# A change to a kernel

A Trainium2 kernel in raw Bass. Each change is traced through the code before it is run; then its result is given, and at the end why.

## The inputs

The reference program's inputs, by name, type and shape:

~~~text
x: float32 [6250, 256]
src: int32 [200000]
dst: int32 [200000]
L0_gnn_W: float32 [512, 256]
L0_gnn_b: float32 [256]
L0_mix_W_qkv: float32 [256, 768]
L0_mix_b_qkv: float32 [768]
L0_mix_W_out: float32 [256, 256]
L0_mix_b_out: float32 [256]
L0_ffn_router_w: float32 [8, 256]
L0_ffn_w1: float32 [8, 682, 256]
L0_ffn_w2: float32 [8, 256, 682]
L0_ffn_w3: float32 [8, 682, 256]
~~~

## The kernel

This version passes the check below. Parts that the changes do not touch are left out, as marked.

~~~python
import concourse.bass as bass
from concourse import mybir
from contextlib import ExitStack
P = 128
F32 = mybir.dt.float32
F16 = mybir.dt.float16
I32 = mybir.dt.int32
U32 = mybir.dt.uint32
ALU = mybir.AluOpType
ACT = mybir.ActivationFunctionType
AX = mybir.AxisListType
RMAX = bass.bass_isa.ReduceOp.max
NODES = 6250
C = 256
KC = C // P
TILES = -(-NODES // P)
NPAD = TILES * P
LAST = NODES - (TILES - 1) * P
EDGES = 200000
ET = -(-EDGES // P)
W = 34
WG = 4
GROUPS = -(-W // WG)
RG = 3
ETW = ET + W + 1
EJ = -(-ET // P)
EXP = 8
HID = 682
FULL = HID // P
HT_FULL = EXP * FULL
REST = HID - FULL * P
HT = HT_FULL + -(-EXP * REST // P)
HPAD = HT * P
MAIN = FULL * P
BT = 4
NB = BT * P
NODE_GROUPS = -(-TILES // BT)
FULL_GROUPS = TILES // BT
UNITS = KC * HT
LOADS = 8
LCOL = UNITS * P // LOADS
XS = 1024.0
TROW = 64
EPS_LN, EPS_DIV, EPS_NORM = 1e-5, 1e-7, 1e-12
TINY = 1e-30
RSQRT_MAGIC = float(0x5F3759DF)
REGION = -(-NODES // P) * P + P
BLOCKS = (2 * NODES + EXP * (P - 1)) // P
SPARE = BLOCKS - -(-2 * NODES // P)
XROWS = EXP * REGION + SPARE * P
XROW = 544
GATES_AT, ID_AT = 2 * C, 2 * C + 2 * EXP
HALF = 3 * P
KT = FULL + 1
W1W3 = 2 * KC * 2 * HID
WEXP = W1W3 + 2 * KT * C
CHUNKS = 2 * KC * EXP // 2 + EXP + 1
STORED = 1
RING = 4
EDGE_ROWS = EJ * P
EDGE = 16
MARKS = P // EDGE
PER = EJ * MARKS
STARTS = PER * P
LAST_START = STARTS - MARKS
SPAN = 2 * TILES
PAIRS = P // 2
PCH = -(-TILES * PAIRS // P)
HALVES = (13, PCH - 13)
NOWHERE = 8191
OH = 8
GI = PAIRS // OH
AD = 2 * TILES
XW = 2 * C + 2
ROUND_AT = (2, 3, 10, 11, 12, 13)
ROUNDS = len(ROUND_AT)
STEPS = BT * GI
def some(n):
    return not (isinstance(n, int) and n == 0)
def rest_pieces(e):
    out, r, end = [], e * REST, (e + 1) * REST
    while r < end:
        n = min(P - r % P, end - r)
        out.append((r - e * REST, n, HT_FULL + r // P, r % P))
        r += n
    return out
def chunk_dmas(c):
    if c < 2 * KC * EXP // 2:
        return 2
    if c < CHUNKS - 1:
        return 1
    return sum(len(rest_pieces(e)) for e in range(EXP))
def chunk_count(c):
    return 16 * sum(chunk_dmas(k) for k in range(c + 1) if k % 4 == c % 4)
def chunk_weight(c):
    return c // EXP if c < 2 * EXP else 2
def tiles_in(g):
    return BT if not isinstance(g, int) else min(BT, TILES - BT * g)
def gnn_mix_moe(nc, x, srcT, dstT, dst_rows, Wg, bg, Wq, Wk, WvT, bq, bk, bv, Wo, bo, rwT, wT, outT):
    with ExitStack() as ctx:
        def sem(name):
            return ctx.enter_context(nc.semaphore(name))
        def sems(name, n):
            return [sem(f"{name}_{i}") for i in range(n)]
        def dram(name, shape, dt=F32):
            return nc.dram_tensor(name, shape, dt).ap()
        XH = dram("xn_split", (NPAD, 2 * C), F16)
        XT = dram("xn_cols", (NPAD, C))
        XD = dram("routed", (XROWS, XROW // 2), I32)
        ACC = dram("summed", (NPAD + P, C))
        WD = dram("w_split", (EXP * P, WEXP), F16)
        MARK = dram("edge_marks", (P, PER))
        EDGES_AT = dram("edge_windows", (STARTS, P), I32)
        def at(name, shape, dt, where):
            return nc.alloc_sbuf_tensor_at(name, shape, dt, offset=origin + where)
        origin = (nc.sbuf_base + 31) // 32 * 32
        ctx.enter_context(nc.sbuf_tensor("arena", [P, 213760 // 4], F32))
        wexp = at("wexp", [P, EXP, WEXP], F16, 0)
        wst = at("wst", [P, 4 * LCOL], F32, 0)
        xin_t = at("xin", [P, BT, BT, C], F32, 22016)
        xtb_t = at("xtb", [P, 2, BT, C], F32, 38400)
        xhb_t = at("xhb", [P, 2, BT, 2 * C], F16, 46592)
        drow_t = at("drow", [P, EJ, P], I32, 54784)
        by_tile_t = at("by_tile", [P, 2, TILES, EJ], F32, 61440)
        marks = at("marks", [P, PCH, PER], F32, 54784)
        found = at("found", [P, PCH * P], I32, 54784)
        rng_t = at("ranges", [P, 560], F32, 70080)
        wsp = at("wsp", [P, 2, 2 * 2 * HID], F16, 22016)
        adj = at("adj", [P, 2, TILES, P], F16, 34112)
        count = at("count", [P, P + AD], F16, 59200)
        hot = at("hot", [P, 2, OH, P + AD], F16, 62816)
        key_b = at("key_b", [P, PCH * P], F16, 73248)
        key_a = at("key_a", [P, PCH * P], F16, 73248 + 6400)
        xres = at("xres", [P, TILES, XW], F16, 86048)
        GROUP = EXP * 2 * WEXP
        xt = at("xt", [P, 2, BT, C], F32, GROUP)
        xnt = at("xnt", [P, 2, BT, C], F32, GROUP + 8192)
        neigh = at("neigh", [P, 2, BT, C], F32, GROUP + 16384)
        query = at("query", [P, BT, C], F32, GROUP + 24576)
        turned = at("turned", [P, BT, C], F32, GROUP + 28672)
        graph = at("graph", [P, BT, C], F32, GROUP + 32768)
        x2 = at("x2", [P, BT, C], F32, GROUP + 36864)
        xrow = at("xrow", [P, 2, BT, XROW], F16, GROUP + 40960)
        comb = at("comb", [P, EJ * P + P], I32, GROUP + 16384)
        src_rows = at("src_rows", [P, EJ * P], F32, GROUP + 16384)
        src_f = at("src_f", [P, EJ * P], F32, GROUP + 28672)
        mine_b = at("mine_b", [P, HALVES[0] * P], F16, GROUP + 28672)
        mine_a = at("mine_a", [P, HALVES[0] * P], F16, GROUP + 28672 + 3328)
        src_i = at("src_i", [P, ETW], I32, GROUP + 40960)
        src_n = at("src_n", [P, EJ * P], I32, GROUP + 40960)
        late_b = at("late_b", [P, HALVES[1] * P], F16, 54784)
        late_a = at("late_a", [P, HALVES[1] * P], F16, 54784 + 3200)
        near = at("near", [P, HALVES[0] * P], F32, GROUP + 40960)
        part = at("part", [P, HALVES[0] * P], F32, GROUP + 16384)
        xb = at("xb", [P, RING, XROW], F16, GROUP + 8192)
        xbt = at("xbt", [P, 2, 2 * C], F16, GROUP + 8192 + 4352)
        sig = at("sig", [P, HID], F32, GROUP + 16384)
        hid = at("hid", [P, KT * P], F32, GROUP + 16384 + 2752)
        yb = at("yb", [P, 2, C], F32, GROUP + 24576)
        hh = at("hh", [P, 2, 2, KT, P], F16, GROUP + 32768)
        sums_in = at("sums_in", [P, 2, 2, BT, C], F32, GROUP)
        outs = at("outs", [P, 2, KC, NB], F32, GROUP + 16384)
        FIXED = GROUP + 50688
# ... lines 164 to 171 left out
        ident = at("ident", [P, P], F32, FIXED + 13376)
        ident_h = at("ident_h", [P, P], F16, FIXED + 13888)
        before = at("before", [P, P], F32, FIXED + 14144)
        ones = at("ones", [P, P], F32, FIXED + 14656)
        padrow = at("padrow", [P, XROW], F16, FIXED + 15168)
        lane = at("lane", [P, P], F16, FIXED + 16256)
        SMALL = FIXED + 16512
        mark = at("mark", [P, PER], F32, SMALL)
        pair0 = at("pair0", [P, PCH], F32, SMALL + 416)
        pgrp = at("pgrp", [P, PCH], F32, SMALL + 544)
        pidx = at("pidx", [P, PCH], I32, SMALL + 672)
        base = at("base", [P, TILES], F32, SMALL + 864)
        nodeid = at("nodeid", [P, BT * NODE_GROUPS], I32, SMALL + 1088)
        tab = at("tab", [P, 3, TROW], I32, SMALL + 1312)
        erow = at("erow", [P, 2 * C + 2], F16, SMALL + 2080)
        ehot = at("ehot", [P, P], F16, SMALL + 3136)
        esrc = at("esrc", [P, 1], I32, SMALL + 3392)
        edst = at("edst", [P, 1], I32, SMALL + 3424)
# ... lines 190 to 216 left out
        two = at("two", [P, 2, BT], F32, SMALL + 6528)
# ... lines 218 to 226 left out
        def tiles4(a):
            return a.rearrange("p (t c) -> p t c", c=C)
# ... lines 229 to 247 left out
        bank = [ctx.enter_context(nc.psum_tensor(f"bank{i}", [P, 512], F32)) for i in range(8)]
        PQ, PT, PR, AG, AB = bank[0:2], bank[2:4], bank[4], bank[5], bank[6:8]
# ... lines 250 to 299 left out
        s_wvo = sem("s_wvo")
        s_wvc = sem("s_wvc")
        s_kxs = sem("s_kxs")
        s_mp = sem("s_mp")
        s_mix = sem("s_mix")
        s_whi = sem("s_whi")
        s_wlo = sem("s_wlo")
        s_wz = sem("s_wz")
        s_ready = sem("s_ready")
        s_mark = sem("s_mark")
        s_src_f = sem("s_src_f")
        s_round = sem("s_round")
        s_round_out = sem("s_round_out")
        s_comb = sem("s_comb")
        s_pidx = sem("s_pidx")
        s_pstart = sem("s_pstart")
        s_keys = sem("s_keys")
        s_hot = sem("s_hot")
        s_used = sem("s_used")
        s_adj = sem("s_adj")
        s_agg = sem("s_agg")
        s_nei = sem("s_nei")
        s_pool = sem("s_pool")
        s_sp = sem("s_sp")
        s_xs = sem("s_xs")
        s_xh = sem("s_xh")
        s_xd = sem("s_xd")
        s_query_psum = sem("s_query_psum")
        s_neigh_psum = sem("s_neigh_psum")
        s_query = sem("s_query")
        s_neigh_t = sem("s_neigh_t")
        s_square = sem("s_square")
        s_query_norm = sem("s_query_norm")
        s_graph_psum = sem("s_graph_psum")
        s_value_psum = sem("s_value_psum")
        s_value = sem("s_value")
        s_square_psum = sem("s_square_psum")
# ... lines 337 to 365 left out
        block = ctx.enter_context(nc.Block())
        ds = bass.ds
        def rows_of(t, first, n):
            return t[ds(first * P, n * P), :].rearrange("(t p) c -> p t c", p=P)
        def raw(c):
            n, k = divmod(c, 2 * KC * EXP // 2)
            if n == 0:
                return wst[:, (c % 4) * LCOL:(c % 4) * LCOL + 2 * HID].rearrange("p (e j) -> p e j", j=HID)
            if c < CHUNKS - 1:
                return wst[:, (c % 4) * LCOL:(c % 4) * LCOL + FULL * C]
            return wst[:, 0:EXP * C].rearrange("p (e j) -> p e j", j=C)
        def split(c):
            if c < 2 * KC * EXP // 2:
                a = wsp[:, c % 2, :].rearrange("p (e h j) -> p h e j", h=2, j=HID)
                return a[:, 0, :, :], a[:, 1, :, :]
            if c < CHUNKS - 1:
                return wsp[:, c % 2, 0:FULL * C], wsp[:, c % 2, FULL * C:2 * FULL * C]
            a = wsp[:, :, :].rearrange("p a n -> p (a n)")[:, 0:2 * EXP * C].rearrange("p (h e j) -> p h e j", h=2, j=C)
            return a[:, 0, :, :], a[:, 1, :, :]
        def pairs(n):
            return [(i, range(2 * i, min(2 * i + 2, n))) for i in range((n + 1) // 2)]
        def first_weight(n, c, h, first):
            return ((n * KC + c) * 2 + h) * HID + first
        def last_weight(h, k):
            return W1W3 + (h * KT + k) * C
        def rounds_before(s):
            return sum(at_ < s for at_ in ROUND_AT)
        def round_banks(s):
            return bank[2 + 2 * ((s - 1) % 2)], bank[3 + 2 * ((s - 1) % 2)]
        def key_tiles(r):
            half, which = divmod(r - 2, 2)
            tiles = ((mine_a, mine_b), (late_a, late_b))[half][which]
            return tiles, (key_a, key_b)[which], HALVES[0] * P * half, HALVES[half]
        def first_pass(step):
            for s in range(NODE_GROUPS + 2):
                step(s, s % BT, {i: tiles_in(s + i) if 0 <= s + i < NODE_GROUPS else 0 for i in range(-2, 3)})
        def node_groups(engine, body):
            with engine.Fori(0, (FULL_GROUPS - 2) // 2) as turn:
                for par in range(2):
                    body(2 * turn + par, par, STEPS)
            for g in range((FULL_GROUPS - 2) // 2 * 2, NODE_GROUPS):
                left = TILES - BT * (g + 1)
                body(g, g % 2, GI * max(0, min(BT, left)))
        def blocks(engine, body):
            for k in range(RING):
                body(k, k)
            with engine.Fori(1, BLOCKS // RING) as turn:
                for k in range(RING):
                    body(RING * turn + k, k)
            for i in range(BLOCKS // RING * RING, BLOCKS):
                body(i, i % RING)
        @block.sync
        def _(sp):
            def load_group(g, k):
                if not (isinstance(g, int) and g < BT):
                    sp.wait_ge(s_kx, BT * (g - BT) + BT)
                    sp.sem_inc(s_sp, 1)
                    sp.wait_ge(s_lnl, g - BT + 1)
                sp.dma_start(xin[k], rows_of(x, BT * g, BT)).then_inc(s_x[k], 16)
            def load_weights(c):
                if c >= 4:
                    sp.wait_ge(s_wm, c - 3)
                n, k = divmod(c, LOADS)
                sp.dma_start(wst[:, (c % 4) * LCOL:(c % 4 + 1) * LCOL], wT[n, :, k * LCOL:(k + 1) * LCOL]).then_inc(s_w[c % 4], 16)
# ... lines 430 to 441 left out
            for dst_, src_ in ((bq_b, bq), (bg_b, bg)):
                sp.dma_start(dst_[:, :], src_.broadcast_to((P, C))).then_inc(s_wld, 16)
            for k in range(KC):
                sp.dma_start(bv_s[:, k:k + 1], bv[k * P:(k + 1) * P, :]).then_inc(s_wld, 16)
# ... lines 446 to 473 left out
            def load_nodes(g, par):
                n = tiles_in(g)
                if not isinstance(g, int) or g > 1:
                    sp.wait_ge(s_norm2, g - 1)
                    sp.sem_inc(s_sp, 1)
                    sp.wait_ge(s_value_psum, g - 1)
                    sp.sem_inc(s_sp, 1)
                    sp.wait_ge(s_x1st[par], 8 * (g - par))
                sp.dma_start(xt[:, par, 0:n, :], rows_of(x, BT * g, n)).then_inc(s_tile[par], 16)
                sp.dma_start(xnt[:, par, 0:n, :], rows_of(XT, BT * g, n)).then_inc(s_tile[par], 16)
# ... lines 484 to 502 left out
            def store_split(c):
# ... lines 504 to 516 left out
                else:
                    for h, part in enumerate(split(c)):
                        first = last_weight(h, FULL)
                        sp.dma_start(to[:, :, first:first + C], part).then_inc(s_wst[c % 2], 16)
            sp.wait_ge(s_kx, TILES)
            sp.dma_start(bo_b, bo.broadcast_to((P, C))).then_inc(s_bo, 16)
            sp.wait_ge(s_xst[0], 48 * 7)
            sp.wait_ge(s_xst[1], 48 * 6)
# ... lines 525 to 539 left out
            def node_group(g, par, sums):
                n = tiles_in(g)
                sp.wait_ge(s_x1, g + 1)
                sp.sem_inc(s_sp, 1)
                sp.dma_start(rows_of(ACC, BT * g, n), xt[:, par, 0:n, :]).then_inc(s_x1st[par], 16)
                if not (isinstance(g, int) and g + 2 >= NODE_GROUPS):
                    load_nodes(g + 2, par)
            node_groups(sp, node_group)
            sp.wait_ge(s_blocks, 1)
            for e in range(EXP):
                first = sp.value_load(padi[0:1, e:e + 1], min_val=e * REGION, max_val=e * REGION + NODES)
                sp.dma_start(XD[ds(first, P), :], padrow[:, :].bitcast(I32)).then_inc(s_fill, 16)
            for e in range(STORED + 1):
                sp.wait_ge(s_wl[e], 16)
# ... lines 554 to 558 left out
            def load_block(i, k):
                first = sp.value_load(rowi[0:1, ds(i, 1)], min_val=0, max_val=XROWS - P)
                sp.dma_start(xb[:, k, :].bitcast(I32), XD[ds(first, P), :]).then_inc(s_xb[k], 16)
            for i in range(RING):
                load_block(i, i)
# ... lines 564 to 575 left out
            def load_sums(g):
                n = tiles_in(g)
                if g >= 4:
                    sp.wait_ge(s_turn, g - 3)
                sp.dma_start(sums_in[:, g // 2 % 2, g % 2, 0:n, :], rows_of(ACC, BT * g, n)).then_inc(s_sum[g % 4], 16)
# ... lines 581 to 593 left out
        def _(pool):
            pool.iota(lane[:, :], [[1, P]], base=0, channel_multiplier=0, allow_small_or_imprecise_dtypes=True)\
                .then_inc(s_const, 1)
            pool.iota(lane8[:, :], [[1, EXP]], base=0, channel_multiplier=0, allow_small_or_imprecise_dtypes=True)\
                .then_inc(s_const, 1)
            pool.iota(base[:, :], [[P, TILES]], base=0, channel_multiplier=0, allow_small_or_imprecise_dtypes=True)\
                .then_inc(s_const, 1)
            pool.iota(kidx, [[1, EJ]], base=0, channel_multiplier=EJ, allow_small_or_imprecise_dtypes=True)\
                .then_inc(s_const, 1)
            pool.memset(one[:, :], 1.0).then_inc(s_const, 1)
# ... lines 604 to 606 left out
            pool.memset(padrow[:, ID_AT + 2:XROW], 0.0).then_inc(s_const, 1)
            pool.iota(padrow[:, ID_AT:ID_AT + 2].bitcast(I32), [[1, 1]], base=NPAD, channel_multiplier=1).then_inc(s_const, 1)
            pool.iota(pair0[:, :], [[2 * P, PCH]], base=0, channel_multiplier=2, allow_small_or_imprecise_dtypes=True)\
                .then_inc(s_const, 1)
            pool.memset(xres[:, :, 2 * C:XW], 1.0).then_inc(s_const, 1)
# ... lines 612 to 615 left out
            pool.affine_select(out=ident[:, :], in_=ident[:, :], compare_op=ALU.not_equal, fill=1.0,
                               base=0, pattern=[[-1, P]], channel_multiplier=1).then_inc(s_ident, 1)
            pool.affine_select(out=before[:, :], in_=before[:, :], compare_op=ALU.is_gt, fill=0.0,
                               base=0, pattern=[[1, P]], channel_multiplier=-1).then_inc(s_ident, 1)
            pool.iota(nodeid[:, :], [[P, BT * NODE_GROUPS]], base=0, channel_multiplier=1).then_inc(s_const, 1)
            pool.iota(offs8[:, :], [[REGION, EXP]], base=0, channel_multiplier=0, allow_small_or_imprecise_dtypes=True)\
                .then_inc(s_const, 1)
            pool.iota(blk[:, :], [[1, BLOCKS]], base=0, channel_multiplier=0, allow_small_or_imprecise_dtypes=True)\
                .then_inc(s_const, 1)
            pool.memset(total[:, :], 0.0).then_inc(s_const, 1)
            pool.wait_ge(s_rloc, 1)
            pool.partition_all_reduce(rall, rloc, P, RMAX).then_inc(s_rall, 1)
            def gather_extra(t):
                first = pool.value_load(tab[0:1, 0, ds(t, 1)], min_val=0, max_val=ET - 1)
                n = pool.value_load(tab[0:1, 1, ds(t, 1)], min_val=0, max_val=ET)
                done = pool.value_load(tab[0:1, 2, ds(t, 1)], min_val=0, max_val=ET * TILES)
                with pool.If(n > 0):
                    with pool.Fori(0, n) as i:
                        pool.wait_ge(s_xd, done + i + 1)
                        col = nc.s_assert_within(first + i, 0, ETW - 1,
                                                 skip_runtime_bounds_check_because="the table's counts end at the last edge tile")
                        pool.dma_start(esrc[:, :], srcT[:, ds(col, 1)], allow_slow_non_contiguous=True).then_inc(s_xi, 16)
                        pool.dma_start(edst[:, :], dstT[:, ds(col, 1)], allow_slow_non_contiguous=True).then_inc(s_xi, 16)
                        pool.wait_ge(s_xi, (done + i) * 32 + 32)
                        pool.sem_inc(s_xs, 1)
                        pool.indirect_dma_start(erow[:, 0:2 * C], None, XH,
                                                bass.IndirectOffsetOnAxis(ap=esrc[:, 0:1], axis=0)).then_inc(s_xr, 16)
            def scatter(g, par):
                pool.wait_ge(s_slot, g + 1)
                pool.sem_inc(s_pool, 1)
                for q in range(tiles_in(g)):
                    rows_ = LAST if isinstance(g, int) and BT * g + q == TILES - 1 else P
                    for k in range(2):
                        pool.indirect_dma_start(XD, bass.IndirectOffsetOnAxis(ap=sloti[0:rows_, par, k, q:q + 1], axis=0),
                                                xrow[0:rows_, par, q, :].bitcast(I32), None).then_inc(s_scat[par], 16)
            pool.wait_ge(s_srcs, 16)
            pool.memset(src_f[:, ETW:EJ * P], 0.0)
            pool.tensor_copy(src_f[:, 0:ETW], src_i[:, :]).then_inc(s_src_f, 1)
            pool.wait_ge(s_pidx, 1)
            pool.wait_ge(s_mst, 16)
            for c in range(PCH):
                pool.indirect_dma_start(marks[:, c, :], None, MARK, bass.IndirectOffsetOnAxis(ap=pidx[:, c:c + 1], axis=0))\
                    .then_inc(s_marks, 16)
            pool.wait_ge(s_pstart, 1)
            pool.wait_ge(s_est, 16 * 4)
            for c in range(PCH):
                pool.indirect_dma_start(found[:, c * P:(c + 1) * P], None, EDGES_AT,
                                        bass.IndirectOffsetOnAxis(ap=pstart[:, c:c + 1], axis=0)).then_inc(s_found, 16)
            pool.wait_ge(s_keys, 2)
            for par in range(2):
                pool.memset(xrow[:, par, :, ID_AT + 2:XROW], 0.0).then_inc(s_const, 1)
            pool.wait_ge(s_round_out, ROUNDS)
            pool.iota(count[:, 0:P], [[1, P]], base=0, channel_multiplier=0, allow_small_or_imprecise_dtypes=True)\
                .then_inc(s_const, 1)
            pool.iota(count[:, P:P + AD], [[1, AD]], base=0, channel_multiplier=0, allow_small_or_imprecise_dtypes=True)\
                .then_inc(s_const, 1)
            pool.wait_ge(s_nloc, 1)
            pool.partition_all_reduce(sc[:, 4:7], sc[:, 0:3], P, RMAX).then_inc(s_nall, 1)
            pool.wait_ge(s_xst[0], 48 * 7)
            pool.wait_ge(s_xst[1], 48 * 6)
            pool.wait_ge(s_tab, 1)
            for t in range(BT):
                gather_extra(t)
            def node_group(g, par, sums):
                for q in range(sums // GI):
                    gather_extra(BT * (g + 1) + q)
                scatter(g, par)
            node_groups(pool, node_group)
            def block_(i, k):
                pool.wait_ge(s_y, i + 1)
                if some(i):
                    pool.sem_inc(s_pool, 1)
                    pool.wait_ge(s_acc, 16 * i)
                pool.sem_inc(s_pool, 1)
                pool.indirect_dma_start(ACC, bass.IndirectOffsetOnAxis(ap=xb[:, k, ID_AT:ID_AT + 2].bitcast(I32), axis=0),
                                        yb[:, k % 2, :], None, compute_op=ALU.add).then_inc(s_acc, 16)
            blocks(pool, block_)
        @block.scalar
        def _(act):
            def round_out(s, r):
                a, b_ = round_banks(s)
                act.wait_ge(s_round, r + 1)
                if r == 0:
                    act.activation(src_rows[:, 0:4 * P], a[:, :], ACT.Copy)
# ... lines 700 to 704 left out
                else:
                    _, keys, first, n = key_tiles(r)
                    act.activation(keys[:, first:first + 8 * P], a[:, :].bitcast(F16), ACT.Copy)
                    last = act.activation(keys[:, first + 8 * P:first + n * P], b_[:, :].bitcast(F16)[:, 0:(n - 8) * P], ACT.Copy)
                    if r == ROUNDS - 1:
                        last = act.activation(held[:, 2:3], b_[:, 400:401], ACT.Copy)
                last.then_inc(s_round_out, 1)
            def adjacency(t, q, i):
                act.wait_ge(s_used, GI * t + i + 3)
                if i == 0 and not (isinstance(t, int) and t < 2):
                    act.wait_ge(s_agg, t - 1)
                for j in range(2):
                    first = 2 * OH * i + OH * j
                    last = act.activation(adj[:, q % 2, :, first:first + OH],
                                          AB[j][:, 0:OH * TILES].rearrange("p (d a) -> p a d", a=TILES), ACT.Copy)
                last.then_inc(s_adj, 1)
            def step(s, k, sizes):
                if n := sizes[0]:
# ... lines 723 to 728 left out
                    last.then_inc(s_lnx, 1)
                    if not (isinstance(s, int) and s < 2):
                        act.wait_ge(s_xst[h], 48 * (s // 2))
                    act.wait_ge(s_lnx, s + 1)
                    act.activation(xhb[h][:, 0:n, 0:C], xin[k][:, 0:n, :], ACT.Copy, scale=XS).then_inc(s_lnh, 1)
                if n := sizes[-2]:
                    for i, tiles in pairs(n):
                        act.wait_ge(s_k2n, 2 * (s - 2) + i + 1)
                        if not (isinstance(s, int) and s < 3):
                            act.wait_ge(s_kx, BT * (s - 3) + 2 * i + 2)
                        for m in tiles:
                            last = act.activation(key4[m], key2[BT * (k % 2) + m], ACT.Square)
                        last.then_inc(s_k4, 1)
                if n := sizes[0]:
                    act.wait_ge(s_lnt, s + 1)
                    if not (isinstance(s, int) and s < 2):
                        act.wait_ge(s_kp, 2 * (s - 2) + 2)
                    for i, tiles in pairs(n):
# ... lines 747 to 765 left out
            def split_high(c):
                act.wait_ge(s_raw[c % 4], chunk_count(c))
                if c >= 2:
                    act.wait_ge(s_wst[c % 2], 16 * (c // 2))
                if c == CHUNKS - 1:
                    act.wait_ge(s_wst[1], 16 * (CHUNKS // 2))
                n = chunk_weight(c)
                act.activation(split(c)[0], raw(c), ACT.Copy, scale=cst[:, n:n + 1]).then_inc(s_whi, 1)
# ... lines 774 to 784 left out
            def node_group(g, par, sums):
                n = tiles_in(g)
                for k in range(STEPS):
                    q, i = divmod(k, GI)
                    t = BT * (g + 1) + q + 1
                    if k < sums and not (isinstance(t, int) and t >= TILES):
                        adjacency(t, q + 1, i)
                    if k == 1:
                        act.wait_ge(s_neigh_psum, g + 1)
                        for j, tiles in pairs(n):
                            last = act.activation(turned[:, 2 * j:2 * j + len(tiles), :],
                                                  PT[j][:, 0:len(tiles) * C].rearrange("p (t c) -> p t c", c=C), ACT.Copy)
                        last.then_inc(s_neigh_t, 1)
                    if k == 2:
                        act.wait_ge(s_query, g + 1)
                    if k in (2, 3):
                        for m in range(2 * (k - 2), min(2 * (k - 1), n)):
                            act.activation(query[:, m, :], query[:, m, :], ACT.Square, accum_out=st[:, m:m + 1])
                    if k == 3:
                        act.drain().then_inc(s_square, 1)
                    if k in (4, 5):
                        for m in range(2 * (k - 4), min(2 * (k - 3), n)):
                            act.activation(x2[:, m, :], query[:, m, :], ACT.Square, accum_out=st[:, 4 + m:5 + m])
                    if k == 5:
                        act.drain().then_inc(s_query_norm, 1)
                    if k == 6:
                        act.wait_ge(s_square_psum, g + 1)
                        for j, tiles in pairs(n):
                            last = act.activation(turned[:, 2 * j:2 * j + len(tiles), :],
                                                  PT[j][:, 0:len(tiles) * C].rearrange("p (t c) -> p t c", c=C), ACT.Copy)
                        last.then_inc(s_square_t, 1)
                    if k == 7:
                        act.wait_ge(s_graph, g + 1)
                        act.activation(graph[:, 0:n, :], graph[:, 0:n, :], ACT.Relu)
                        act.drain()
                    if k in (8, 9):
                        for m in range(2 * (k - 8), min(2 * (k - 7), n)):
                            act.activation(x2[:, m, :], graph[:, m, :], ACT.Square, accum_out=st[:, 8 + m:9 + m])
                    if k == 9:
                        act.drain().then_inc(s_graph_norm, 1)
                    if k == 18:
                        act.wait_ge(s_stat, g + 1)
                    if k in (18, 19):
                        for m in range(2 * (k - 18), min(2 * (k - 17), n)):
                            act.activation(x2[:, m, :], xt[:, par, m, :], ACT.Identity,
                                           scale=st[:, 16 + m:17 + m], bias=st[:, 20 + m:21 + m])
                    if k == 19:
                        act.drain().then_inc(s_norm2, 1)
                    if k == 20:
                        if not isinstance(g, int) or g > 1:
                            act.wait_ge(s_scat[par], 2 * BT * 8 * (g - par))
                        act.activation(xrow[:, par, 0:n, 0:C], x2[:, 0:n, :], ACT.Copy, scale=XS).then_inc(s_high, 1)
                    if k == 25:
                        act.wait_ge(s_less, g + 1)
                        act.activation(ex[:, 0:n, :], less[:, 0:n, :], ACT.Exp).then_inc(s_exp, 1)
# ... lines 840 to 843 left out
            def silu(i, a):
                act.wait_ge(s_h[a], i + 1)
                if some(i):
                    act.wait_ge(s_hid[a], i)
                o, m = (0, HALF) if a == 0 else (HALF, HID)
                act.activation(sig[:, o:m], H1[a][:, 0:m - o], ACT.Silu, scale=cst[:, 3:4]).then_inc(s_sig[a], 1)
            def high(i, k, a):
                act.wait_ge(s_htp[a], i + 1)
                act.activation(hh[:, k % 2, 0, 3 * a:3 * a + 3, :], HTP[a][:, 0:HALF].rearrange("p (t n) -> p t n", n=P),
                               ACT.Copy).then_inc(s_hi[a], 1)
            def turn_input(i, k):
                act.wait_ge(s_xtp, i + 1)
                act.activation(xbt[:, k % 2, :], XTP[:, 0:C].bitcast(F16), ACT.Copy).then_inc(s_xt, 1)
            def block_(i, k):
                if not some(i):
                    turn_input(0, 0)
                silu(i, 0)
                if some(i):
                    high(i - 1, k - 1, 1)
                if not (isinstance(i, int) and i == BLOCKS - 1):
                    turn_input(i + 1, k + 1)
                silu(i, 1)
                high(i, k, 0)
            blocks(act, block_)
            high(BLOCKS - 1, BLOCKS - 1, 1)
            for g in range(NODE_GROUPS):
                n = tiles_in(g) * P
                act.wait_ge(s_turn, g + 1)
                if g >= 2:
                    act.wait_ge(s_out[g % 2], 16 * KC * (g // 2))
                act.activation(outs[:, g % 2, 0, 0:n], bank[2 * (g % 2)][:, 0:n], ACT.Copy).then_inc(s_outs[0], 1)
        @block.tensor
        def _(pe):
            pe.sem_inc(s_used, 2)
            for free in (s_xd, s_nei):
                pe.sem_inc(free, 1)
            def open_sum(bank_):
                pe.matmul(bank_[:, :], padrow[:, 0:P], padrow[:, 0:2 * C],
                          start=True, stop=False, skip_group_check=True)
            def build(t, i):
                pe.wait_ge(s_hot, GI * t + i + 1)
                if some(t) or i:
                    pe.wait_ge(s_adj, GI * t + i)
                for w in range(OH):
                    last = pe.matmul(AB[w // 4][:, (w % 4) * AD:(w % 4 + 1) * AD], hot[:, i % 2, w, 0:P], hot[:, i % 2, w, P:P + AD],
                                     start=True, stop=True)
                last.then_inc(s_used, 1)
            def gather_sum(t, q, i):
                if i == 0:
                    pe.wait_ge(s_nei, t + 1)
                    pe.wait_ge(s_adj, GI * t + GI)
                for a in range(TILES * i // GI, TILES * (i + 1) // GI):
                    pe.matmul(AG[:, 0:C], adj[:, q % 2, a, :], xres[:, a, 0:C], start=(a == 0), stop=False, skip_group_check=True)
                    pe.matmul(AG[:, 0:C + 1], adj[:, q % 2, a, :], xres[:, a, C:2 * C + 1], start=False, stop=(a == TILES - 1),
                              skip_group_check=True)
                if i == 0:
                    n = pe.value_load(tab[0:1, 1, ds(t, 1)], min_val=0, max_val=ET)
                    with pe.If(n > 0):
                        done = pe.value_load(tab[0:1, 2, ds(t, 1)], min_val=0, max_val=ET * TILES)
                        with pe.Fori(0, n) as k:
                            pe.wait_ge(s_xr, (done + k) * 16 + 16)
                            pe.wait_ge(s_xh, done + k + 1)
                            pe.matmul(AG[:, 0:C], ehot[:, :], erow[:, 0:C], start=False, stop=False,
                                      skip_group_check=True)
                            pe.matmul(AG[:, 0:C + 1], ehot[:, :], erow[:, C:2 * C + 1], start=False, stop=False,
                                      skip_group_check=True).then_inc(s_xd, 1)
                if i == GI - 1:
                    pe.drain().then_inc(s_agg, 1)
            def round_(s, r):
# ... lines 913 to 919 left out
                if r < 2:
# ... lines 921 to 924 left out
                    if r == 1:
                        last = pe.matmul(b_[:, P:2 * P], ones[:, :], spread[:, :], start=True, stop=True)
                else:
                    tiles, _, _, n = key_tiles(r)
                    for j in range(n):
                        to = (a, b_)[j // 8][:, :].bitcast(F16)
                        last = pe.transpose(to[:, j % 8 * P:(j % 8 + 1) * P], tiles[:, j * P:(j + 1) * P], ident_h[:, :])
                    if r == ROUNDS - 1:
# ... lines 933 to 1015 left out
            def half(q):
                return slice((q % 2) * C, (q % 2) * C + C)
# ... lines 1018 to 1095 left out
            def turn_input(i, k):
                pe.wait_ge(s_xb[k % RING], 4 * (i - k % RING) + 16 if not isinstance(i, int) else 16 * (i // RING) + 16)
                if some(i):
                    pe.wait_ge(s_xt, i)
                for j in range(2 * KC):
                    last = pe.transpose(XTP[:, 0:C].bitcast(F16)[:, j * P:(j + 1) * P], xb[:, k % RING, j * P:(j + 1) * P], ident_h[:, :])
                last.then_inc(s_xtp, 1)
            def first(i, k, a, e):
                o, m = (0, HALF) if a == 0 else (HALF, HID)
                if some(i):
                    pe.wait_ge(s_hid[a], i)
                turns = [(j, h) for j in range(2 * KC) for h in ((0, 1) if j < KC else (0,))]
                for n, (j, h) in enumerate(turns):
                    for w, H in enumerate((H1, H3)):
                        f = first_weight(w, j % KC, h, o)
                        last = pe.matmul(H[a][:, 0:m - o], xbt[:, k % 2, j * P:(j + 1) * P],
                                         wexp[:, ds(e, 1), f:f + m - o].rearrange("p e j -> p (e j)"),
                                         start=(n == 0), stop=(n == len(turns) - 1))
                last.then_inc(s_h[a], 1)
            def turn_hidden(i, a):
                pe.wait_ge(s_hid[a], i + 1)
                if some(i):
                    pe.wait_ge(s_lo[a], i)
                for j in range(3):
                    last = pe.transpose(HTP[a][:, j * P:(j + 1) * P], hid[:, (3 * a + j) * P:(3 * a + j + 1) * P], ident[:, :])
                last.then_inc(s_htp[a], 1)
# ... lines 1122 to 1134 left out
            def expert(i):
                return pe.value_load(expi[0:1, ds(i, 1)], min_val=0, max_val=EXP - 1)
            pe.wait_ge(s_blocks, 2)
            def block_(i, k):
                if not some(i):
                    turn_input(0, 0)
                e = expert(i)
                pe.wait_ge(s_ready, e + 1)
                pe.wait_ge(s_xt, i + 1)
                first(i, k, 0, e)
                if some(i):
                    turn_hidden(i - 1, 1)
                if not (isinstance(i, int) and i == BLOCKS - 1):
                    turn_input(i + 1, k + 1)
                first(i, k, 1, e)
                turn_hidden(i, 0)
                if some(i):
                    second(i - 1, k - 1, expert(i - 1))
# ... lines 1153 to 1168 left out
        def _(dve):
            def link(_=None):
                dve.drain()
# ... lines 1172 to 1219 left out
            def node_scales(g, k, n):
                h = k % 2
                dve.wait_ge(s_x[k], 16 * (g // BT) + 16 if isinstance(g, int) else BT * (g - k) + 16)
                if not (isinstance(g, int) and g < 2):
                    dve.wait_ge(s_lnx, g - 1)
# ... lines 1225 to 1239 left out
            def node_low(g, k, n):
                dve.wait_ge(s_lnh, g + 1)
                dve.scalar_tensor_tensor(out=xhb[k % 2][:, 0:n, C:2 * C], in0=xin[k][:, 0:n, :], scalar=XS,
                                         in1=xhb[k % 2][:, 0:n, 0:C], op0=ALU.mult, op1=ALU.subtract).then_inc(s_lnl, 1)
            def key_divide(g, k, n):
                o = BT * (k % 2)
                for i, tiles in pairs(n):
                    dve.wait_ge(s_k2, 2 * g + i + 1)
                    a, b_ = tiles[0], tiles[-1] + 1
                    dve.tensor_scalar(sc[:, 0 + a:0 + b_], sc[:, 80 + o + a:80 + o + b_], EPS_DIV, None, ALU.add)
                    link()
                    dve.reciprocal(sc[:, 4 + a:4 + b_], sc[:, 0 + a:0 + b_])
                    link()
                    for m in tiles:
                        last = dve.tensor_scalar(key2[o + m], key2[o + m], sc[:, 4 + m:5 + m], None, ALU.mult)
                    last.then_inc(s_k2n, 1)
            def greatest(c, m):
                dve.wait_ge(s_w[m], 16 * (c // 4) + 16 if isinstance(c, int) else 4 * (c - m) + 16)
                dve.tensor_reduce(wmx[:, ds(c, 1)], wst[:, m * LCOL:(m + 1) * LCOL], AX.X, ALU.max, apply_absolute_value=True).then_inc(s_wm, 1)
            def centre(weights, cols):
                for i, wgt in enumerate(weights):
                    dve.tensor_reduce(cols[:, i:i + 1], wgt, AX.X, ALU.add)
                link()
                dve.tensor_scalar(cols[:, 3:6], cols[:, 0:3], 1.0 / C, None, ALU.mult)
                link()
                for i, wgt in enumerate(weights):
                    dve.tensor_scalar(wgt, wgt, cols[:, 3 + i:4 + i], None, ALU.subtract)
# ... lines 1267 to 1313 left out
            def halves():
                return [(0, HALVES[0]), (HALVES[0], HALVES[1])]
            def edge_words():
                dve.wait_ge(s_round_out, 2)
                dve.tensor_copy(src_n[:, :], src_rows[:, :])
                words = drow_t[:, :, :].rearrange("p j e -> p (j e)")
                dve.tensor_scalar(words, words, float(NOWHERE), None, ALU.min)
                link()
                dve.tensor_scalar(words, words, 13, None, ALU.logical_shift_left)
                dve.memset(comb[:, EJ * P:EJ * P + P], NOWHERE << 13)
                link()
                dve.tensor_tensor(comb[:, 0:EJ * P], words, src_n[:, :], ALU.bitwise_or)
                dve.drain().then_inc(s_comb, 1)
            def first_marks():
                for c, n in halves():
                    a = near[:, 0:n * P].rearrange("p (c j) -> p c j", j=P)
                    dve.tensor_tensor(a, tops[:, None, :].broadcast_to((P, n, P)), pair0[:, c:c + n, None].broadcast_to((P, n, P)), ALU.is_lt)
                    link()
                    dve.tensor_reduce(pgrp[:, c:c + n], a, AX.X, ALU.add)
                    link()
                dve.tensor_scalar(pgrp[:, :], pgrp[:, :], float(P - 1), None, ALU.min)
                link()
                dve.tensor_copy(pidx[:, :], pgrp[:, :])
                dve.drain().then_inc(s_pidx, 1)
# ... lines 1338 to 1351 left out
            def keys(half):
# ... lines 1353 to 1362 left out
                dve.tensor_tensor(b_.rearrange("p (c s) -> p c s", s=P), a.bitcast(I32).rearrange("p (c s) -> p c s", s=P),
                                  pair0[:, c:c + n, None].broadcast_to(by_pair), ALU.subtract)
                link()
                dve.tensor_scalar(b_, b_, -1.0, 2.0, ALU.max, ALU.min)
# ... lines 1367 to 1370 left out
                dve.tensor_scalar(a.bitcast(I32), words, P - 1, None, ALU.bitwise_and)
                dve.tensor_scalar(b_, to_a[:, :], (AD - 1) / 2, None, ALU.subtract)
                link()
                dve.tensor_copy(to_b[:, :], a.bitcast(I32))
                dve.tensor_tensor(b_, b_, b_, ALU.mult)
                link()
                dve.tensor_scalar(b_, b_, (AD / 2) ** 2, None, ALU.is_le)
                link()
                dve.tensor_reduce(held[:, half:half + 1], b_, AX.X, ALU.add)
                dve.drain().then_inc(s_keys, 1)
            def centre_query():
                dve.wait_ge(s_wld, 16 * 9)
                centre((wq_s[:, 0, :], wq_s[:, 1, :], bq_b[:, :]), sc[:, 88:94])
                for k in range(KC):
                    dve.tensor_scalar(bvr[:, k, :], ident[:, :], 0.0, bv_s[:, k:k + 1], ALU.mult, ALU.add)
                dve.drain().then_inc(s_cent, 1)
            def extra_flag():
                dve.wait_ge(s_round_out, ROUNDS)
                dve.tensor_scalar(held[:, 3:4], held[:, 2:3], float(EDGES), None, ALU.not_equal)
                link()
                dve.tensor_scalar(held[:, 5:6], held[:, 3:4], -1000.0, None, ALU.mult)
                link()
                dve.tensor_scalar(key_a[:, :], key_a[:, :], held[:, 5:6], None, ALU.add)
                range_table()
            node_scales(0, 0, BT)
# ... lines 1396 to 1403 left out
            def weight_scales():
                dve.wait_ge(s_nall, 1)
                dve.tensor_scalar(sc[:, 8:11], sc[:, 4:7], TINY, None, ALU.max)
                link()
                p = sc[:, 12:15]
                dve.tensor_scalar(p.bitcast(I32), sc[:, 8:11].bitcast(I32), 0x7F800000, None, ALU.bitwise_and)
                link()
                dve.tensor_scalar(cst[:, 0:3].bitcast(I32), p.bitcast(I32), -1.0, float((127 + 127 + 13) << 23),
                                  ALU.mult, ALU.add)
                dve.tensor_scalar(cst[:, 3:4], p[:, 0:1], 2.0 ** -23, None, ALU.mult)
                dve.tensor_tensor(cst[:, 5:6], p[:, 0:1], p[:, 1:2], ALU.mult)
                link()
                dve.tensor_scalar(cst[:, 4:5], cst[:, 0:1], 2.0 ** -39, None, ALU.mult)
                dve.tensor_scalar(cst[:, 5:6], cst[:, 5:6], p[:, 2:3], 2.0 ** -10, ALU.mult, ALU.mult)
                dve.drain().then_inc(s_cst, 1)
            def one_hots(t, i):
                dve.wait_ge(s_used, GI * t + i + 1)
                first = PAIRS * t + OH * i
                for o, n, key in ((0, P, key_b), (P, AD, key_a)):
                    last = dve.tensor_tensor(hot[:, i % 2, :, o:o + n], count[:, None, o:o + n].broadcast_to((P, OH, n)),
                                             key[:, ds(first, OH)][:, :, None].broadcast_to((P, OH, n)), ALU.is_equal)
                last.then_inc(s_hot, 1)
            def one_hots_extra(t):
                n = dve.value_load(tab[0:1, 1, ds(t, 1)], min_val=0, max_val=ET)
                with dve.If(n > 0):
                    done = dve.value_load(tab[0:1, 2, ds(t, 1)], min_val=0, max_val=ET * TILES)
                    with dve.Fori(0, n) as k:
                        dve.wait_ge(s_xs, done + k + 1)
                        dve.wait_ge(s_xd, done + k + 1)
                        dve.tensor_scalar(edf[:, :], edst[:, :], base[:, ds(t, 1)], None, ALU.subtract)
                        dve.drain()
                        dve.tensor_scalar(ehot[:, :], lane[:, :], edf[:, 0:1], None, ALU.is_equal).then_inc(s_xh, 1)
            def neighbours(t, q, par):
                dve.wait_ge(s_agg, t + 1)
                dve.tensor_scalar(sc[:, 34:35], AG[:, C:C + 1], 1.0, None, ALU.max)
                link()
                dve.reciprocal(sc[:, 35:36], sc[:, 34:35])
                link()
                dve.tensor_scalar(neigh[:, par, q, :], AG[:, 0:C], sc[:, 35:36], 1.0 / XS, ALU.mult, ALU.mult)\
                    .then_inc(s_nei, 1)
            def split_low(c):
                dve.wait_ge(s_whi, c + 1)
                n = chunk_weight(c)
                high, low = split(c)
                dve.scalar_tensor_tensor(out=low, in0=raw(c), scalar=cst[:, n:n + 1], in1=high,
                                         op0=ALU.mult, op1=ALU.subtract).then_inc(s_wlo, 1)
                if c == CHUNKS - 4:
                    link()
                    dve.memset(wst[:, 0:EXP * C], 0.0).then_inc(s_wz, 1)
            extra_flag()
            dve.wait_ge(s_const, 20)
            for i in range(GI):
                one_hots(0, i)
            one_hots(1, 0)
# ... lines 1458 to 1483 left out
            for k in range(STEPS):
                q, i = divmod(k, GI)
                q1, i1 = divmod(k + 1, GI)
                one_hots(q1 + 1, i1)
                if i == 0:
# ... lines 1489 to 1677 left out
            def gated(i, a):
                dve.wait_ge(s_sig[a], i + 1)
                o, m = (0, HALF) if a == 0 else (HALF, HID)
                dve.scalar_tensor_tensor(out=hid[:, o:m], in0=H3[a][:, 0:m - o], scalar=cst[:, 4:5], in1=sig[:, o:m],
                                         op0=ALU.mult, op1=ALU.mult).then_inc(s_hid[a], 1)
            def low(i, k, a):
                dve.wait_ge(s_hi[a], i + 1)
                dve.tensor_tensor(hh[:, k % 2, 1, 3 * a:3 * a + 3, :], HTP[a][:, 0:HALF].rearrange("p (t n) -> p t n", n=P),
                                  hh[:, k % 2, 0, 3 * a:3 * a + 3, :], ALU.subtract).then_inc(s_lo[a], 1)
            def result(i, k):
                sel, gate = gsel[:, k % 2, 0:EXP], gsel[:, k % 2, EXP:EXP + 1]
                dve.scalar_tensor_tensor(out=sel, in0=lane8[:, :], scalar=expf[:, ds(i, 1)],
                                         in1=xb[:, k % RING, GATES_AT:ID_AT].bitcast(F32), op0=ALU.is_equal, op1=ALU.mult)
                link()
                dve.tensor_reduce(gate, sel, AX.X, ALU.add)
                link()
                dve.wait_ge(s_yp, i + 1)
                if not isinstance(i, int) or i > 1:
                    dve.wait_ge(s_acc, 16 * (i - 1))
                dve.tensor_scalar(yb[:, k % 2, :], YP[:, 0:C], gate, cst[:, 5:6], ALU.mult, ALU.mult).then_inc(s_y, 1)
            def block_(i, k):
                gated(i, 0)
                if some(i):
                    low(i - 1, k - 1, 1)
                gated(i, 1)
                low(i, k, 0)
                if some(i):
                    result(i - 1, k - 1)
# ... lines 1706 to 1714 left out
def kernel(x, src, dst, L0_gnn_W, L0_gnn_b, L0_mix_W_qkv, L0_mix_b_qkv, L0_mix_W_out, L0_mix_b_out,
# ... lines 1716 to 1719 left out
    def pad(a, n, value=0):
        out = np.full((n,) + a.shape[1:], value, a.dtype)
        out[:a.shape[0]] = a
        return out
    def hidden_rows(w):
        a = np.concatenate([w[:, :FULL * P].reshape(-1, C), w[:, FULL * P:].reshape(-1, C)])
        return pad(a, HPAD)
# ... lines 1727 to 1746 left out
    args = [nc.dram_tensor(k, v.shape, mybir.dt.from_np(v.dtype), kind="ExternalInput").ap() for k, v in arrays.items()]
    out = nc.dram_tensor("out_t", (C, NODES), F32, kind="ExternalOutput").ap()
# ... lines 1749 to 1752 left out
~~~

## The check

Each version is built for the chip and then run in the instruction-level simulator with its race detector on. The run must end, and the outputs must be finite and agree with the reference within bounds. A version can fail by a data race, a semaphore race, a deadlock, NaN or inf, wrong values, a read of memory that it has not written, or a refusal by the build. The simulator fills memory that was never written with NaN and refuses most reads of bytes that still belong to an earlier tile.

## Change 1, to the kernel above

~~~diff
--- before.py
+++ after.py
@@ -127,8 +127,8 @@
         rng_t = at("ranges", [P, 560], F32, 70080)
         wsp = at("wsp", [P, 2, 2 * 2 * HID], F16, 22016)
         adj = at("adj", [P, 2, TILES, P], F16, 34112)
-        count = at("count", [P, P + AD], F16, 59200)
-        hot = at("hot", [P, 2, OH, P + AD], F16, 62816)
+        count = at("count", [P, P + AD, 2], F16, 59200)
+        hot = at("hot", [P, 2, OH // 2, P + AD, 2], F16, 62816)
         key_b = at("key_b", [P, PCH * P], F16, 73248)
         key_a = at("key_a", [P, PCH * P], F16, 73248 + 6400)
         xres = at("xres", [P, TILES, XW], F16, 86048)
@@ -665,9 +665,9 @@
             for par in range(2):
                 pool.memset(xrow[:, par, :, ID_AT + 2:XROW], 0.0).then_inc(s_const, 1)
             pool.wait_ge(s_round_out, ROUNDS)
-            pool.iota(count[:, 0:P], [[1, P]], base=0, channel_multiplier=0, allow_small_or_imprecise_dtypes=True)\
+            pool.iota(count[:, 0:P, :], [[1, P], [0, 2]], base=0, channel_multiplier=0, allow_small_or_imprecise_dtypes=True)\
                 .then_inc(s_const, 1)
-            pool.iota(count[:, P:P + AD], [[1, AD]], base=0, channel_multiplier=0, allow_small_or_imprecise_dtypes=True)\
+            pool.iota(count[:, P:P + AD, :], [[1, AD], [0, 2]], base=0, channel_multiplier=0, allow_small_or_imprecise_dtypes=True)\
                 .then_inc(s_const, 1)
             pool.wait_ge(s_nloc, 1)
             pool.partition_all_reduce(sc[:, 4:7], sc[:, 0:3], P, RMAX).then_inc(s_nall, 1)
@@ -885,7 +885,8 @@
                 if some(t) or i:
                     pe.wait_ge(s_adj, GI * t + i)
                 for w in range(OH):
-                    last = pe.matmul(AB[w // 4][:, (w % 4) * AD:(w % 4 + 1) * AD], hot[:, i % 2, w, 0:P], hot[:, i % 2, w, P:P + AD],
+                    last = pe.matmul(AB[w // 4][:, (w % 4) * AD:(w % 4 + 1) * AD], hot[:, i % 2, w // 2, 0:P, w % 2],
+                                     hot[:, i % 2, w // 2, P:P + AD, w % 2],
                                      start=True, stop=True)
                 last.then_inc(s_used, 1)
             def gather_sum(t, q, i):
@@ -1420,8 +1421,10 @@
                 dve.wait_ge(s_used, GI * t + i + 1)
                 first = PAIRS * t + OH * i
                 for o, n, key in ((0, P, key_b), (P, AD, key_a)):
-                    last = dve.tensor_tensor(hot[:, i % 2, :, o:o + n], count[:, None, o:o + n].broadcast_to((P, OH, n)),
-                                             key[:, ds(first, OH)][:, :, None].broadcast_to((P, OH, n)), ALU.is_equal)
+                    by_two = (P, OH // 2, n, 2)
+                    keys_ = key[:, ds(first, OH)].rearrange("p (w two) -> p w two", two=2)
+                    last = dve.tensor_tensor(hot[:, i % 2, :, o:o + n, :], count[:, None, o:o + n, :].broadcast_to(by_two),
+                                             keys_[:, :, None, :].broadcast_to(by_two), ALU.is_equal)
                 last.then_inc(s_hot, 1)
             def one_hots_extra(t):
                 n = dve.value_load(tab[0:1, 1, ds(t, 1)], min_val=0, max_val=ET)
~~~

### Trace

1. The hunks in order.
 - `count` goes from `[P, P + AD]` to `[P, P + AD, 2]` at the same offset 59200. `hot` goes from `[P, 2, OH, P + AD]` to `[P, 2, OH // 2, P + AD, 2]` at 62816.
 - The two Pool iotas into `count` gain a pattern dimension `[0, 2]`.
 - `build` takes both matmul operands from `hot[:, i % 2, w // 2, ..., w % 2]`.
 - `one_hots` compares in pairs, over shape `(P, OH // 2, n, 2)`.
 - No semaphore, wait or PSUM range is altered.

2. Sizes and places. TILES = 49, AD = 98, so P + AD = 226. `count` was 226 * 2 = 452 bytes, ending at 59652; it becomes 904 bytes, ending at 60104. `hot` was 2 * 8 * 226 * 2 = 7232 bytes, and is now 2 * 4 * 226 * 2 * 2 = 7232, ending at 70048, below `rng_t` at 70080. `adj` is 2 * 49 * 128 * 2 = 25088 bytes from 34112, so it ends exactly at 59200. The gap to `hot` runs to 62816, and `count` stays inside it. No neighbour of the same phase is hit.

3. Does the added range 59652 to 60104 belong to an earlier tile still in use?
 - The early tenants are `drow_t` (54784 to 61440), `marks` (PCH = 25, 25 * 104 * 4 = 10400 bytes, to 65184), `found` (12800 bytes, to 67584) and `late_a` (54784 + 3200 = 57984, 12 * 128 * 2 = 3072 bytes, to 61056).
 - All four already covered the old 59200 to 59652, so the tenants of the added bytes are the same.
 - The last of them is `late_a`, read by the PE transposes `tiles[:, j * P:(j + 1) * P]` in the late rounds. ACT waits `s_round` and then increments `s_round_out`. Pool issues the iotas only after `pool.wait_ge(s_round_out, ROUNDS)`.
 - The `late_a` writes by DVE precede those rounds through `s_keys`, and the keys are made from `found`. The waits inside `round_` are left out, but they are untouched and already governed the old bytes.
 - Closed by that wait. At the other end, `wexp` expert 3 occupies 51168 to 68224, which contains the whole of `count` both before and after, along with most of `hot`. The added bytes thus come under the same expert load as the old ones.

4. Does the iota fill every element of `count`? The first output `count[:, 0:P, :]` is 128 by 2, with pattern `[[1, P], [0, 2]]`: element (c, two) gets c. The second is 98 by 2 and gets 0 to 97, twice each. Together they are 256 + 196 = 452 elements, the whole tile. Values up to 127 are exact in F16, and the imprecise-dtype flag is still given. The output is SBUF, which GpSimd may write. The zero step is in the value pattern only, so no address is written twice. Each iota still increments `s_const` once, and DVE's `dve.wait_ge(s_const, 20)` precedes the first `one_hots`, so the sum it waits for is unchanged.

5. Are the new Vector operands legal in shape? Out is `hot[:, i % 2, :, o:o + n, :]`, with free steps and counts [452, 4], [2, n], [1, 2]. The first input is [0, 4], [2, n], [1, 2]. The key input is [2, 4], [0, n], [1, 2]. Each has three free dimensions. The Trainium skill's page on DVE scalar operands names the tensor_tensor layout as three 3-D patterns, and its SBUF page takes the partitions apart from the element step pairs through dim 0 and an active-channel count. Three free dimensions therefore fit, and two of the three patterns also merge to fewer. All operands are F16 in SBUF starting at partition 0, so no quadrant mismatch arises.

6. Does the split of the key slice work with a dynamic start? `key[:, ds(first, OH)]` has eight contiguous columns, and the rearrange with `two=2` yields 4 by 2. The kernel already rearranges a `ds` slice in `wexp[:, ds(e, 1), f:f + m - o].rearrange(...)`. `first = PAIRS * t + OH * i` is 64t + 8i, so it is a multiple of 8: t = 0, i = 0 gives 0; t = 24, i = 3 gives 1560; t = 48, i = 7 gives 3128, ending at 3136 within 25 * 128 = 3200. No access runs out of bounds.

7. Does the matmul select the same one-hot as before? Element (w2, o + c, two) is `count[o + c] == key[first + 2 * w2 + two]`. For w = 0 the matmul takes (0, 0), key first + 0. For w = 3 it takes w2 = 1, two = 1, key first + 3. For w = 7 it takes (3, 1), key first + 7. The stationary range 0:P holds the comparison with `key_b`, and P:P + AD that with `key_a`, as before. The PSUM target `AB[w // 4][:, (w % 4) * AD:...]` is unchanged, at most 392 columns of 512. The sums are identical.

8. Is a stride of two elements legal on the PE? The operands are [row, 128], [2, 128] and [row, 128], [2, 98], each element-aligned at 2 bytes. Odd w starts 2 bytes later, which F16 permits. The skill's TensorE page gives column steps from -1,023 to 1,024 even for the fast weight load, so step 2 is within it. The last element is at 225 * 2 + 1 = 451 of 452, so it stays in its pair block.

9. Does the finer interleaving open a race on `hot`? One wait still covers all eight planes of a slot. With k = GI * t + i, `one_hots` waits `s_used` >= k + 1, starting from 2. For k = 0 and 1 this is free; for k = 2 it needs 3, the increment on the last matmul of build 0, which used slot 0; for k = 391 it needs 392, reached by build 389, also slot 1. PE matmuls complete in program order, so the increment on w = 7 covers the rest. In the other direction, `s_hot` is incremented on the `key_a` compare, second in the DVE queue, and `build` waits k + 1. The two compares write disjoint column ranges, in the same order on the same queue as before the change. The handshake holds.

10. Is any reader left on the old layout? The printed lines have only the iotas, `one_hots` and `build` as users of `count` and `hot`, all converted together. Unseen lines are not assumed to add one.

11. Forecast: nothing found fails. The riskiest new access is the wider `count` write over `late_a`, closed by `pool.wait_ge(s_round_out, ROUNDS)`. Next is the three-dimensional key operand, which the instruction layout admits. The change reads as a layout change with paired contiguous F16 elements, and a pass is expected.

Verdict before the run: it passes the check (chance of passing: 90 in 100).

### Result

The version passed the check. It also gave the right result on a Trainium2 chip.

## Why change 1 passed

A near version was refused by the build:

~~~text
AssertionError: tensor_tensor on nc.gpsimd: is_equal with in0 dt.float16, in1 dt.float16 and out dt.float16 has no Pool-engine datapath: with a floating-point out the Pool engine runs only pow, or add, subtract and mult on floating-point inputs (neuron-cc: NCC_IBIR766 "the Pool engine only supports pow/add/subtract/mult for float TensorTensor", or NCC_IXCG966 / NCC_IXCG083 when in0 is a 32- or 64-bit integer); use nc.vector.tensor_tensor
  line 1762, in kernel: gnn_mix_moe(nc, *args, out)
  line 594, in gnn_mix_moe: @block.gpsimd
  line 684, in _: first_one_hots(0, i)
[cut]
~~~

From that version to this one (the hunks that bear on the fault; 4 others are left out):

~~~diff
--- before.py
+++ after.py
@@ -642,9 +641,4 @@
                         pool.indirect_dma_start(erow[:, 0:2 * C], None, XH,
                                                 bass.IndirectOffsetOnAxis(ap=esrc[:, 0:1], axis=0)).then_inc(s_xr, 16)
-            def first_one_hots(t, i):
-                pool.wait_ge(s_used, GI * t + i + 1)
-                pool.tensor_tensor(hot[:, i % 2, :, P:P + AD], count[:, None, P:P + AD].broadcast_to((P, OH, AD)),
-                                   key_a[:, ds(PAIRS * t + OH * i, OH)][:, :, None].broadcast_to((P, OH, AD)), ALU.is_equal)\
-                    .then_inc(s_hot_a, 1)
             def scatter(g, par):
                 pool.wait_ge(s_slot, g + 1)
@@ -681,17 +675,9 @@
             pool.wait_ge(s_xst[1], 48 * 6)
             pool.wait_ge(s_tab, 1)
-            for i in range(GI):
-                first_one_hots(0, i)
             for t in range(BT):
                 gather_extra(t)
-                for i in range(GI):
-                    first_one_hots(t + 1, i)
             def node_group(g, par, sums):
                 for q in range(sums // GI):
-                    t = BT * (g + 1) + q
-                    gather_extra(t)
-                    if not (isinstance(t, int) and t + 1 >= TILES):
-                        for i in range(GI):
-                            first_one_hots(t + 1, i)
+                    gather_extra(BT * (g + 1) + q)
                 scatter(g, par)
             node_groups(pool, node_group)
@@ -1435,6 +1421,10 @@
                 dve.wait_ge(s_used, GI * t + i + 1)
                 first = PAIRS * t + OH * i
-                dve.tensor_tensor(hot[:, i % 2, :, 0:P], count[:, None, 0:P].broadcast_to((P, OH, P)),
-                                  key_b[:, ds(first, OH)][:, :, None].broadcast_to((P, OH, P)), ALU.is_equal).then_inc(s_hot, 1)
+                for o, n, key in ((0, P, key_b), (P, AD, key_a)):
+                    by_two = (P, OH // 2, n, 2)
+                    keys_ = key[:, ds(first, OH)].rearrange("p (w two) -> p w two", two=2)
+                    last = dve.tensor_tensor(hot[:, i % 2, :, o:o + n, :], count[:, None, o:o + n, :].broadcast_to(by_two),
+                                             keys_[:, :, None, :].broadcast_to(by_two), ALU.is_equal)
+                last.then_inc(s_hot, 1)
             def one_hots_extra(t):
                 n = dve.value_load(tab[0:1, 1, ds(t, 1)], min_val=0, max_val=ET)
~~~

The change re-pairs the layout but leaves both compares on the Vector engine: `last = dve.tensor_tensor(hot[:, i % 2, :, o:o + n, :], ...)`, with F16 inputs and output and `ALU.is_equal`. Each operand has three free dimensions, the shape of three 3-D patterns that the Trainium skill's page on DVE scalar operands gives for tensor_tensor.

The near version moved the `key_a` half to Pool as `pool.tensor_tensor(..., ALU.is_equal)` in `first_one_hots`. The build refused the first call, `first_one_hots(0, i)`. The rule comes from the message: with a floating-point out, Pool's tensor_tensor runs only pow, or add, subtract and mult on floating-point inputs. The GPSIMD page does not state that rule; it only advises Vector for elementwise work. Nothing after that call was built, so the near version's extra `s_hot_a` handshake was not run.

The layout could most easily have broken in the index. Element `(w // 2, c, w % 2)` is written from key column `first + w`, and `build` reads `hot[:, i % 2, w // 2, 0:P, w % 2]`, so the same one-hot reaches each matmul. Both iotas use `[0, 2]`, which fills all 256 + 196 = 452 elements of `count`, and `pool.wait_ge(s_round_out, ROUNDS)` precedes them.

The trace in hindsight. The forecast was right. Step 7 decided the values and step 5 the operand shapes; the recount agrees with 452 elements, 7232 bytes, 60104 and 70048, and with build 389 freeing slot 1 for k = 391. Step 5 took the Vector engine for granted and did not weigh engine against operation and dtype, which is the point the near version failed on. Step 3 rests partly on the left-out `round_` and `keys`, as it says for `round_`. Step 9 closes the first compare partly on "in the same order on the same queue as before the change", which is weak. The build settles that the three-dimensional operands and stride-two matmul reads are accepted, and the separate chip run gave the right result.

To carry over. When a one-hot compare is relaid or moved between engines, check that the engine accepts that operation with those dtypes (a floating-point `is_equal` tensor_tensor is refused on Pool), then match each written index to the matmul's read index.
